# A change to a kernel

A Trainium2 kernel in raw Bass. Each change is traced through the code before it is run; then its result is given, and at the end why.

## The inputs

The reference program's inputs, by name, type and shape:

~~~text
L0_attn_encodings: float32 [32, 256, 128]
L0_attn_attn_W: float32 [128, 384]
L0_attn_attn_b: float32 [384]
L0_attn_out_W: float32 [128, 128]
L0_attn_out_b: float32 [128]
L0_ffn_Wg: float32 [8, 128]
L0_ffn_W1: float32 [8, 512, 128]
L0_ffn_b1: float32 [8, 512]
L0_ffn_W2: float32 [8, 128, 512]
L0_ffn_b2: float32 [8, 128]
L1_attn_W_qkv: float32 [384, 128]
L1_ffn_shared_up: float32 [512, 128]
L1_ffn_shared_gate: float32 [512, 128]
L1_ffn_shared_down: float32 [128, 512]
L1_ffn_routed_up: float32 [7, 512, 128]
L1_ffn_routed_gate: float32 [7, 512, 128]
L1_ffn_routed_down: float32 [7, 128, 512]
L1_ffn_router_w: float32 [7, 128]
~~~

## The kernel

This version passes the check below. Parts that the changes do not touch are left out, as marked.

~~~python
from contextlib import ExitStack
import numpy as np
import concourse.bass as bass
from concourse import mybir
from concourse.alu_op_type import AluOpType as ALU
F32 = mybir.dt.float32
F32R = mybir.dt.float32r
BF16 = mybir.dt.bfloat16
I32 = mybir.dt.int32
ACT = mybir.ActivationFunctionType
AX = mybir.AxisListType
P = 128
D = 128
BATCH, SEQ = 32, 256
TOKENS = BATCH * SEQ
TILES = TOKENS // P
GROUP = 4
# ... lines 18 to 23 stand in the diff
TOP = 2
FT = 256
NT0, NT1 = ((TOP * TOKENS + e * (FT - 1)) // FT for e in (E0, E1))
ROWS = FT * (NT0 + 1)
# ... lines 28 to 34 stand in the diff
    c = np.zeros((P, C_ALL), np.float32)
    c[:, C_ID:C_ID + P] = np.eye(P)
# ... lines 37 to 49 stand in the diff
        self.experts, self.tiles = experts, tiles
        self.weight = [sb(f"weight{k}", [P, TILES], F32) for k in range(TOP)]
        self.slot = [sb(f"slot{k}", [P, TILES], I32) for k in range(TOP)]
        self.expert_of_tile = sb("expert_of_tile", [1, tiles], I32)
def weighted_add(nc, x, tile, got, weight):
    at = x[:, bass.ds(tile, 1), :].squeeze(1)
    return nc.vector.scalar_tensor_tensor(at, got, weight[:, bass.ds(tile, 1)], at, ALU.mult, ALU.add)
def norm_and_route(nc, layer, x, xn, xnT, const, const_bf, gateT, routing, gated_softmax, background,
                   x_in=None, const_loaded=None, const_bf_set=None, results=None):
    E = routing.experts
    ident = const[:, C_ID:C_ID + P]
    with ExitStack() as ctx:
        sb = lambda n, s, d=F32: ctx.enter_context(nc.sbuf_tensor(f"{layer}_{n}", s, d))
        pb = lambda n, s, d=F32: ctx.enter_context(nc.psum_tensor(f"{layer}_{n}", s, d))
        sem = lambda n: ctx.enter_context(nc.semaphore(f"{layer}_{n}"))
# ... lines 65 to 79 left out
        xn_kept = [sem(f"xn_kept{i}") for i in range(2)]
        xnT_kept = [sem(f"xnT_kept{i}") for i in range(2)]
        group_in = [sem(f"group_in{i}") for i in range(2)]
# ... lines 83 to 86 left out
        half_added, added, moments_ready, stats_ready, xn_ready, turned_ready, xnT_ready = (
            sem(n) for n in ("half_added", "added", "moments_ready", "stats_ready", "xn_ready", "turned_ready", "xnT_ready"))
        logit_ready, logit_read, hits_ready, counts_ready = (sem(n) for n in ("logit_ready", "logit_read", "hits_ready", "counts_ready"))
        exp_asked, exp_ready, chain = (sem(n) for n in ("exp_asked", "exp_ready", "chain"))
        var_ready, root_ready = sem("var_ready"), sem("root_ready")
        block = ctx.enter_context(nc.Block())
        def wait(eng, semaphore, value):
            if not isinstance(value, int) or value > 0:
                eng.wait_ge(semaphore, value)
# ... lines 96 to 104 left out
        def _(dve):
# ... lines 106 to 122 left out
            def moments(g, i):
# ... lines 124 to 129 left out
                nc.vector.tensor_tensor(dmean[i][:], m_even, m_odd, ALU.subtract).then_inc(moments_ready, 1)
                nc.vector.tensor_tensor(var[i][:], q_even, q_odd, ALU.add).then_inc(moments_ready, 1)
                dve.wait_ge(moments_ready, 5 * g + 3)
                nc.vector.tensor_tensor(dmean[i][:], dmean[i][:], dmean[i][:], ALU.mult).then_inc(moments_ready, 1)
                nc.vector.tensor_scalar(var[i][:], var[i][:], 1.0 / D, EPS, ALU.mult, ALU.add).then_inc(moments_ready, 1)
                dve.wait_ge(moments_ready, 5 * g + 5)
                nc.vector.scalar_tensor_tensor(var[i][:], dmean[i][:], 0.25, var[i][:], ALU.mult, ALU.add).then_inc(var_ready, 1)
# ... lines 137 to 233 left out
        def _(pool):
# ... lines 235 to 245 left out
            else:
                for t in range(TILES):
# ... lines 248 to 250 left out
                    for k in range(TOP):
                        at = bass.IndirectOffsetOnAxis(ap=results[1].slot[k][:, t:t + 1], axis=0)
# ... lines 253 to 255 left out
        def _(act):
            def normalise(g, i, turn):
# ... lines 258 to 260 left out
                for t in range(GROUP):
                    last = nc.scalar.activation(xn_now[i][:, t:t + 1, :], x[:, bass.ds(GROUP * g + t, 1), :], ACT.Identity,
                                                bias=shift[i][:, t:t + 1], scale=rstd[i][:, t:t + 1])
# ... lines 264 to 340 left out
def expert_tiles(nc, layer, tiles, const, packs, gated, routed, rows_in, rows_out, routing, x=None, xnT=None, out=None):
    ident = const[:, C_ID:C_ID + P]
    W = pack_cols(gated)
    S = FT // P
    with ExitStack() as ctx:
        sb = lambda n, s, d=F32: ctx.enter_context(nc.sbuf_tensor(f"{layer}_{n}", s, d))
        pb = lambda n, s, d=F32: ctx.enter_context(nc.psum_tensor(f"{layer}_{n}", s, d))
        sem = lambda n: ctx.enter_context(nc.semaphore(f"{layer}_{n}"))
        pack = [sb(f"pack{i}", [P, W]) for i in range(UNROLL if routed else 1)]
        tok = [sb(f"tok{i}", [P, S, D]) for i in range(UNROLL)] if routed else None
        xT = [sb(f"xT{i}", [P, FT]) for i in range(2)]
# ... lines 352 to 400 left out
        def _(pe):
# ... lines 402 to 408 left out
            def hidden(tile):
# ... lines 410 to 415 left out
                for half in range(2):
# ... lines 417 to 422 left out
                    for k, bank in enumerate(into):
                        for c in range(2):
                            o = k * HID + (2 * half + c) * P
                            last = nc.tensor.matmul(bank[:, c, :], wp(j)[:, o:o + P], src, start=(c == 0), stop=(c == 1),
                                                    skip_group_check=True)
# ... lines 428 to 478 left out
        def _(dve):
            def take_turned(tile):
# ... lines 481 to 484 left out
                nc.vector.tensor_copy(xT[j % 2][:], turned[:]).then_inc(xT_ready, 1)
            def multiply(tile):
                i, j = tile.i, tile.place
                dve.wait_ge(y_ready, START + i - 1)
                for half in range(2):
                    dve.wait_ge(hid_ready, START + 4 * i + 2 * half + 2)
                    dve.wait_ge(silu_ready, 2 * i + half + 1)
                    nc.vector.tensor_tensor(hT[j % 2][:, 2 * half:2 * half + 2, :], hid_ps[2 * half + 1][:], silu[half][:],
                                            ALU.mult).then_inc(hT_ready, 1)
            def take_y(tile):
                i, j = tile.i, tile.place
                dve.wait_ge(y_ready, START + i + 1)
                if not routed:
                    at = x[:, bass.ds(S * i, S), :]
                    nc.vector.tensor_tensor(at, at, y_ps[j % 2][:], ALU.add).then_inc(y_kept, 1)
# ... lines 500 to 511 left out
                else:
                    b = 2 * HID + CH
                    bias = wp(j)[:, b:b + D].unsqueeze(1).to_broadcast([P, S, D])
                    nc.vector.tensor_tensor(y[j % NY][:], y_ps[j % 2][:], bias, ALU.add).then_inc(y_kept, 1)
# ... lines 516 to 534 left out
        def _(pool):
            for i in range(tiles if not routed else 0):
                if i >= UNROLL:
                    pool.wait_ge(added, i - UNROLL + 1)
                for s in range(S):
                    for k in range(TOP):
                        at = bass.IndirectOffsetOnAxis(ap=routing.slot[k][:, S * i + s:S * i + s + 1], axis=0)
                        nc.gpsimd.indirect_dma_start(got[i % UNROLL][s][k][:], None, rows_out, at).then_inc(gathered[i % UNROLL], 16)
def scatter_of(nc, xn, rows, routing, scattered):
    def scatter(pool, first, end):
        for t in range(first, end):
            for k in range(TOP):
                at = bass.IndirectOffsetOnAxis(ap=routing.slot[k][:, t:t + 1], axis=0)
                nc.gpsimd.indirect_dma_start(rows, at, xn[:, t, :], None).then_inc(scattered, 16)
# ... lines 549 to 555 stand in the diff
    causal = const_bf[:, C_MB:C_MB + P].unsqueeze(1).to_broadcast([P, 2, P])
    with ExitStack() as ctx:
# ... lines 558 to 572 stand in the diff
        inv = sb("inv", [P, H])
        o_tok = [sb(f"o_tok{i}", [P, H, HS]) for i in range(2)]
# ... lines 575 to 588 stand in the diff
            sem(n) for n in ("a_ready", "b_ready", "exp_a", "exp_b", "probs_ready", "weighed", "oT_ready"))
        back_filled, inv_ready, otok_ready, cols_filled, cols_ready, out_filled, out_taken, x_added = (
            sem(n) for n in ("back_filled", "inv_ready", "otok_ready", "cols_filled", "cols_ready", "out_filled", "out_taken",
                             "x_added"))
        zero_set, constants_set = sem("zero_set"), sem("constants_set")
        block = ctx.enter_context(nc.Block())
        def wait(eng, semaphore, value):
            if not isinstance(value, int) or value > 0:
                eng.wait_ge(semaphore, value)
        def steps(eng, step):
            step(0, 0, "A")
# ... lines 600 to 602 left out
                step(2 * r + 3, 1, "ABCD")
                step(2 * r + 4, 0, "ABCD")
            step(BATCH - 1, 1, "ABCD")
            step(BATCH, 0, "BCD")
            step(BATCH + 1, 1, "CD")
# ... lines 608 to 680 stand in the diff
                if g == 0:
                    wait(pe, out_taken, s)
                if g == 2:
                    pe.wait_ge(oT_ready, 2 * s + 1)
                at = (g % 2) * SEQ
                for m in range(HM):
                    nc.tensor.matmul(bank_m[2][32 * m:32 * m + 32, at:at + SEQ], v_ones[p][:, 0, HM * g + m, :], probs_a[g % 2][:, m, :],
                                     start=True, stop=False, skip_group_check=True)
                for m in range(HM):
                    last = nc.tensor.matmul(bank_m[2][32 * m:32 * m + 32, at + P:at + SEQ], v_ones[p][:, 1, HM * g + m, :],
                                            probs_b[g % 2][:, m, :], start=False, stop=True, skip_group_check=True)
                last.then_inc(weighed, 1)
# ... lines 693 to 699 left out
            def to_columns(s):
                pe.wait_ge(otok_ready, 2 * s + 2)
                for t in range(2):
                    last = nc.tensor.transpose(bank_m[2][:, t * P:(t + 1) * P], o_tok[t][:].rearrange("p h d -> p (h d)"), ident)
                last.then_inc(cols_filled, 1)
            def project_out(s):
                pe.wait_ge(cols_ready, s + 1)
                for t in range(2):
                    last = nc.tensor.matmul(bank_m[2][:, t * D:(t + 1) * D], o_cols[:, t * P:(t + 1) * P], w_out[:],
                                            start=(t == 0), stop=(t == 1), skip_group_check=True)
                last.then_inc(out_filled, 1)
            def step(t, p, stages):
                a, b, c, d = (t - i for i in range(4))
# ... lines 713 to 748 stand in the diff
            pe.wait_ge(constants_set, 1)
            steps(pe, step)
        @block.sync
        def _(sp):
            def load(s, p):
                wait(sp, v_filled, s - 1)
                sp.dma_start(xT[p][:], xnT[:, bass.ds(s * SEQ, SEQ)]).then_inc(xT_in[p], 16)
            for s in range(2):
                load(s, s)
            with sp.Fori(0, BATCH // 2 - 1) as r:
                for p in range(2):
                    load(2 * r + (2 + p), p)
            for p in range(2):
# ... lines 762 to 785 stand in the diff
                                     ACT.Copy).then_inc(oT_ready, 1)
            def keep_cols(s):
                act.wait_ge(cols_filled, s + 1)
                nc.scalar.activation(o_cols[:], bank_m[2][:, 0:SEQ], ACT.Copy).then_inc(cols_ready, 1)
# ... lines 790 to 834 stand in the diff
                for u in range(first, end):
                    t, h = u // 2 % 2, HM * (u // 4) + 2 * (u % 2)
                    dve.wait_ge(s_ready, 16 * s + u + 1)
                    nc.vector.reduce_max(maxima[:, t, h:h + 2], bank_s[u % 2][:, :, 0:(t + 1) * P], AX.X).then_inc(max_ready, 1)
            def split_maxima(s):
                dve.wait_ge(max_ready, 16 * (s + 1))
                wait(dve, max_turned, 2 * s)
                high, low = (minus_max[:, :, :, a, :].rearrange("p t g m -> p (t g) m") for a in range(2))
                src = maxima[:].rearrange("p t (g m) -> p (t g) m", m=HM)
                nc.vector.tensor_scalar(high, src, -1.0, None, ALU.mult).then_inc(minus_high, 1)
                dve.wait_ge(minus_high, s + 1)
                nc.vector.scalar_tensor_tensor(low, src, -1.0, high, ALU.mult, ALU.subtract).then_inc(minus_ready, 1)
            def normalise(s, t):
                dve.wait_ge(back_filled, 2 * s + t + 1)
                heads = bank_m[2][:].rearrange("p (h c) -> p h c", c=32)
                nc.vector.reciprocal(inv[:], heads[:, :, HS]).then_inc(inv_ready, 1)
                dve.wait_ge(inv_ready, 2 * s + t + 1)
                nc.vector.tensor_tensor(o_tok[t][:], heads[:, :, 0:HS], inv[:].unsqueeze(2).to_broadcast([P, H, HS]),
                                        ALU.mult).then_inc(otok_ready, 1)
            def add_out(s):
                dve.wait_ge(out_filled, s + 1)
                nc.vector.tensor_tensor(with_bias[:], bank_m[2][:, 0:2 * D].rearrange("p (t d) -> p t d", t=2),
                                        b_out[:].unsqueeze(1).to_broadcast([P, 2, D]), ALU.add).then_inc(out_taken, 1)
                dve.wait_ge(out_taken, s + 1)
                at = x[:, bass.ds(2 * s, 2), :]
                nc.vector.tensor_tensor(at, at, with_bias[:], ALU.add).then_inc(x_added, 1)
            def step(t, p, stages):
                a, b, c, d = (t - i for i in range(4))
                A, B, C, D_ = (n in stages for n in "ABCD")
# ... lines 864 to 886 stand in the diff
            last.then_inc(constants_set, 1)
            dve.wait_ge(constants_set, 1)
# ... lines 889 to 904 stand in the diff
                for half in range(2):
                    if t > 1:
# ... lines 907 to 913 stand in the diff
def attention(nc, x, xnT, const, w_q, w_k, w_v, scatter, scattered_all):
    ident = const[:, C_ID:C_ID + P]
    with ExitStack() as ctx:
        sb = lambda n, s, d=F32: ctx.enter_context(nc.sbuf_tensor(f"att1_{n}", s, d))
        pb = lambda n, s, d=F32: ctx.enter_context(nc.psum_tensor(f"att1_{n}", s, d))
        sem = lambda n: ctx.enter_context(nc.semaphore(f"att1_{n}"))
        xT = [sb(f"xT{i}", [P, SEQ]) for i in range(2)]
        qT, kT = sb("qT", [P, SEQ]), sb("kT", [P, SEQ])
        v = [sb(f"v{i}", [P, 2, D]) for i in range(2)]
# ... lines 923 to 930 left out
        xT_in = [sem(f"xT_in{i}") for i in range(2)]
        names = ("qk_ready", "qk_taken", "v_ready", "v_taken", "s_ready", "top_ready", "minus_ready", "probs_ready",
                 "turned_ready", "probsT_ready", "o_ready", "inv_ready", "x_added")
        (qk_ready, qk_taken, v_ready, v_taken, s_ready, top_ready, minus_ready, probs_ready,
         turned_ready, probsT_ready, o_ready, inv_ready, x_added) = (sem(n) for n in names)
        block = ctx.enter_context(nc.Block())
        def wait(eng, semaphore, value):
            if not isinstance(value, int) or value > 0:
                eng.wait_ge(semaphore, value)
# ... lines 940 to 947 left out
        def _(pe):
            def project(s, p):
                pe.wait_ge(xT_in[p], 8 * (s - p) + 16)
                wait(pe, qk_taken, 2 * s)
                for which, w in enumerate((w_q, w_k)):
                    last = nc.tensor.matmul(qk_ps[:, which, :], w[:], xT[p][:], start=(which == 0), stop=(which == 1),
                                            skip_group_check=True)
                last.then_inc(qk_ready, 1)
            def project_v(s, p):
                wait(pe, v_taken, s)
                for t in range(2):
                    last = nc.tensor.matmul(v_ps[:, t, :], xT[p][:, t * P:(t + 1) * P], w_v[:], start=(t == 0), stop=(t == 1),
                                            skip_group_check=True)
                last.then_inc(v_ready, 1)
            def scores(s, p):
                pe.wait_ge(qk_taken, 2 * s + 2)
                wait(pe, probs_ready, 2 * s - 2)
                for t in range(2):
                    last = nc.tensor.matmul(s_ps[p][:, t, :], qT[:, t * P:(t + 1) * P], kT[:], start=(t == 0), stop=(t == 1),
                                            skip_group_check=True)
                last.then_inc(s_ready, 1)
            def turn(s, p):
                pe.wait_ge(probs_ready, 2 * s + 2)
                wait(pe, probsT_ready, s)
# ... lines 972 to 975 left out
            def weigh(s, p):
                pe.wait_ge(probsT_ready, s + 1)
                pe.wait_ge(v_taken, s + 1)
                wait(pe, x_added, s)
                for t in range(2):
                    for k in range(2):
                        last = nc.tensor.matmul(o_ps[:, t, :], probsT[:, k, t, :], v[p][:, k, :], start=(k == 0), stop=(k == 1))
                last.then_inc(o_ready, 1)
# ... lines 984 to 998 left out
        def _(sp):
            def load(s, p):
                wait(sp, v_ready, s - 1)
# ... lines 1002 to 1010 left out
        def _(act):
# ... lines 1012 to 1016 left out
            def exponentials(s, p):
                act.wait_ge(minus_ready, s + 1)
                wait(act, turned_ready, s - 1)
                wait(act, x_added, s - 1)
                for t in range(2):
                    nc.scalar.activation(probs[p][:, t, :], s_ps[p][:, t, :], ACT.Exp, bias=minus_top[p][:, t:t + 1],
                                         accum_out=total[p][:, t:t + 1]).then_inc(probs_ready, 1)
# ... lines 1024 to 1038 left out
        def _(dve):
            def take_v(s, p):
                dve.wait_ge(v_ready, s + 1)
                wait(dve, o_ready, s - 1)
                nc.vector.tensor_copy(v[p][:], v_ps[:]).then_inc(v_taken, 1)
            def maxima(s, p):
# ... lines 1045 to 1047 left out
                wait(dve, probs_ready, 2 * s - 2)
                nc.vector.tensor_scalar(minus_top[p][:], top[:], -1.0, None, ALU.mult).then_inc(minus_ready, 1)
            def add_out(s, p):
                dve.wait_ge(probs_ready, 2 * s + 2)
                wait(dve, x_added, s)
                nc.vector.reciprocal(inv[:], total[p][:]).then_inc(inv_ready, 1)
                dve.wait_ge(inv_ready, s + 1)
                dve.wait_ge(o_ready, s + 1)
                for t in range(2):
                    at = x[:, bass.ds(2 * s + t, 1), :].squeeze(1)
                    last = nc.vector.scalar_tensor_tensor(at, o_ps[:, t, :], inv[:, t:t + 1], at, ALU.mult, ALU.add)
                last.then_inc(x_added, 1)
# ... lines 1060 to 1073 left out
def program(nc, x_in, constants, gate0, gate1, att0, att1, packs0, packs1, out):
    rows_in, rows_out = (nc.dram_tensor(n, [rows, D], F32, kind="Internal").ap() for n, rows in (("rows_in", ROWS), ("rows_out", FT * NT0)))
    with ExitStack() as ctx:
        def sb(name, shape, dt=F32):
            return ctx.enter_context(nc.sbuf_tensor(name, shape, dt))
        x, xn, xnT = sb("x", [P, TILES, D]), sb("xn", [P, TILES, D]), sb("xnT", [P, TOKENS])
        const = sb("const", [P, C_ALL])
        const_bf = sb("const_bf", [P, C_REV], BF16)
        gates = [sb("gate0", [P, E0]), sb("gate1", [P, E1])]
        routing = [Routing(ctx, nc, f"routing{l}", e, n) for l, (e, n) in enumerate(((E0, NT0), (E1, NT1)))]
        const_in, const_bf_set, zero_set, rows_zeroed = (
            ctx.enter_context(nc.semaphore(n)) for n in ("const_in", "const_bf_set", "zero_set", "rows_zeroed"))
# ... lines 1086 to 1097 left out
        with ExitStack() as layer:
            parts = [layer.enter_context(nc.sbuf_tensor(f"att0_w{i}", list(a.shape), F32)) for i, a in enumerate(att0)]
            with nc.sbuf_tensor("zero", [P, ZEROED], F32) as zero:
                def prepare(pool, groups_ready, all_groups):
                    nc.gpsimd.memset(zero[:], 0.0).then_inc(zero_set, 1)
                    pool.wait_ge(*const_loaded)
                    nc.gpsimd.tensor_copy(const_bf[:], const[:, 0:C_REV]).then_inc(const_bf_set, 1)
                    load_weights(pool, 0, parts, att0)
                    pool.wait_ge(zero_set, 1)
# ... lines 1107 to 1114 left out
        with ExitStack() as layer:
# ... lines 1116 to 1118 left out
            attention(nc, x, xnT, const, *parts, *scatters[1])
        expert_tiles(nc, "experts1", NT1, const, packs1[0:E1], True, True, rows_in, rows_out, routing[1])
        expert_tiles(nc, "shared", TOKENS // FT, const, packs1[E1:E1 + 1], True, False, None, rows_out, routing[1],
                     x=x, xnT=xnT, out=out)
def kernel(L0_attn_encodings, L0_attn_attn_W, L0_attn_attn_b, L0_attn_out_W, L0_attn_out_b, L0_ffn_Wg, L0_ffn_W1, L0_ffn_b1,
           L0_ffn_W2, L0_ffn_b2, L1_attn_W_qkv, L1_ffn_shared_up, L1_ffn_shared_gate, L1_ffn_shared_down, L1_ffn_routed_up,
           L1_ffn_routed_gate, L1_ffn_routed_down, L1_ffn_router_w):
    import concourse.bacc as bacc
    from concourse.bass_utils import run_bass_kernel_spmd
# ... lines 1128 to 1140 stand in the diff
    packs0 = np.concatenate([host(L0_ffn_W1).transpose(0, 2, 1), down_rows(host(L0_ffn_W2)),
                             host(L0_ffn_b1).reshape(E, CH, P).transpose(0, 2, 1),
                             np.broadcast_to(host(L0_ffn_b2)[:, None], (E, P, D))], 2)
    experts = lambda routed, shared: np.concatenate([host(routed), host(shared)[None]])
    packs1 = np.concatenate([experts(L1_ffn_routed_gate, L1_ffn_shared_gate).transpose(0, 2, 1),
                             experts(L1_ffn_routed_up, L1_ffn_shared_up).transpose(0, 2, 1),
                             down_rows(experts(L1_ffn_routed_down, L1_ffn_shared_down))], 2)
    arrays = {"x": host(L0_attn_encodings).reshape(TOKENS, D), "constants": shape_constants(), "gate0": host(L0_ffn_Wg).T,
              "gate1": host(L1_ffn_router_w).T, "packs0": packs0, "packs1": packs1}
    arrays |= {f"att0_{i}": a for i, a in enumerate(att0)} | {f"att1_{i}": a for i, a in enumerate(att1)}
# ... lines 1151 to 1158 left out
~~~

## The check

Each version is built for the chip and then run in the instruction-level simulator with its race detector on. The run must end, and the outputs must be finite and agree with the reference within bounds. A version can fail by a data race, a semaphore race, a deadlock, NaN or inf, wrong values, a read of memory that it has not written, or a refusal by the build. The simulator fills memory that was never written with NaN and refuses most reads of bytes that still belong to an earlier tile.

## Change 1, to the kernel above

~~~diff
--- before.py
+++ after.py
@@ -18,6 +18,7 @@
 GROUPS = TILES // GROUP
 H, HS = 16, D // 16
 HG, HM = 4, 4
+MAX_ROW = 96
 HID = 512
 CH = HID // P
 E0, E1 = 8, 7
@@ -28,7 +29,7 @@
 ZEROED = 16 * P
 NEG = -1.0e30
 EPS = 1e-5
-C_ID, C_TRI, C_ONE, C_MB, C_RM, C_SEL, C_REV, C_TB = 0, 128, 256, 384, 512, 516, 1028, 1036
+C_ID, C_TRI, C_ONE, C_MB, C_RM, C_REV, C_TB = 0, 128, 256, 384, 512, 520, 528
 C_ALL = C_TB + NT0
 def shape_constants():
     p = np.arange(P)
@@ -37,13 +38,19 @@
     c[:, C_TRI:C_TRI + P] = p[:, None] < p[None, :]
     c[:, C_ONE:C_ONE + P] = 1.0
     c[:, C_MB:C_MB + P] = np.where(p[None, :] > p[:, None], NEG, 0.0)
-    c[:, C_RM:C_RM + HM] = (p[:, None] % 32) // HS == np.arange(HM)[None]
-    for m in range(HM):
-        c[m, C_SEL + m * P:C_SEL + (m + 1) * P] = 1.0
-        c[HM + m, C_SEL + m * P:C_SEL + (m + 1) * P] = 1.0
+    c[:, C_RM:C_RM + HM] = np.where(p[:, None] < MAX_ROW, p[:, None] % 32 // HS, (p[:, None] - MAX_ROW) % HM) == np.arange(HM)[None]
+    c[:, C_RM + HM] = (p >= MAX_ROW) & (p < MAX_ROW + 2 * HM)
     c[:, C_REV:C_REV + 8] = 8 - np.arange(8)
     c[:, C_TB:C_TB + NT0] = FT * np.arange(NT0)
     return c
+def half_selectors():
+    sel = np.zeros((P, 2, 2, HG, P), np.float32)
+    for which, low_part in enumerate((2, 1)):
+        for part in range(3):
+            for g in range(HG):
+                for n in range(HM * HS):
+                    sel[HM * HS * g + n, which, int(part == low_part), g, 32 * part + n] = 1.0
+    return sel.reshape(P, -1)
 class Routing:
     def __init__(self, ctx, nc, name, experts, tiles):
         sb = lambda n, s, d: ctx.enter_context(nc.sbuf_tensor(f"{name}_{n}", s, d))
@@ -549,7 +556,7 @@
     def wait_for_all(pool):
         pool.wait_ge(scattered, 16 * TOP * TILES)
     return scatter, wait_for_all
-def causal_attention(nc, x, xnT, const, const_bf, w_q, w_k, w_v, b_qk, b_v, w_out, b_out, scatter,
+def causal_attention(nc, x, xnT, const, const_bf, w_q, w_k, w_v, b_qk, b_v, w_out, b_out, selectors, scatter,
                      scattered_all):
     ident = const[:, C_ID:C_ID + P]
     ident_bf = const_bf[:, C_ID:C_ID + P]
@@ -558,15 +565,16 @@
         sb = lambda n, s, d=F32: ctx.enter_context(nc.sbuf_tensor(f"att_{n}", s, d))
         pb = lambda n, s, d=F32: ctx.enter_context(nc.psum_tensor(f"att_{n}", s, d))
         sem = lambda n: ctx.enter_context(nc.semaphore(f"att_{n}"))
+        select = sb("select", [P, 2, 2, HG, P], F32R)
         xT = [sb(f"xT{i}", [P, SEQ]) for i in range(2)]
-        full = [sb(f"{n}_full", [P, HG, SEQ]) for n in "qk"]
-        q_rows = sb("q_rows", [P, HG, SEQ], F32R)
-        q_member = [sb(f"q_member{i}", [P, HG, HM, SEQ], F32R) for i in range(2)]
-        k_rows = [sb(f"k_rows{i}", [P, HG, SEQ], F32R) for i in range(2)]
+        full = sb("full", [P, 2, SEQ])
+        high, low = (sb(n, [P, 2, SEQ], F32R) for n in ("high", "low"))
+        q_rows = [sb(f"q_rows{i}", [P, HG, SEQ], F32R) for i in range(2)]
+        k_rows = sb("k_rows", [P, HG, SEQ])
+        k_member = [sb(f"k_member{i}", [P, HG, HM, SEQ], F32R) for i in range(2)]
         v_ones = [sb(f"v_ones{i}", [P, 2, H, 32]) for i in range(2)]
         maxima = sb("maxima", [P, 2, H])
         minus_max = sb("minus_max", [P, 2, HG, 2, HM], BF16)
-        max_rows = sb("max_rows", [P, HG, SEQ], BF16)
         probs_a = [sb(f"probs_a{i}", [P, HM, SEQ]) for i in range(2)]
         probs_b = [sb(f"probs_b{i}", [P, HM, P]) for i in range(2)]
         oT = sb("oT", [P, HG, SEQ])
@@ -575,14 +583,13 @@
         o_cols = sb("o_cols", [P, SEQ])
         with_bias = sb("with_bias", [P, 2, D])
         bank_s = [pb(f"bank_s{i}", [P, 2, SEQ]) for i in range(2)]
-        bank_a = pb("bank_a", [P, HM, SEQ])
-        bank_b = pb("bank_b", [P, HM, P])
+        bank_a = [pb(f"bank_a{i}", [P, 2, SEQ]) for i in range(2)]
+        bank_b = pb("bank_b", [P, 2, SEQ])
         bank_m = [pb(f"bank_m{i}", [P, 512]) for i in range(3)]
         xT_in = [sem(f"xT_in{i}") for i in range(2)]
-        q_filled, q_biased, q_high, q_halves, q_ready = (
-            sem(n) for n in ("q_filled", "q_biased", "q_high", "q_halves", "q_ready"))
-        k_filled, k_biased, k_high, k_halves, v_filled, v_ready = (
-            sem(n) for n in ("k_filled", "k_biased", "k_high", "k_halves", "v_filled", "v_ready"))
+        qk_filled, qk_biased, high_set, halves, stack_q, stack_k, q_ready, k_kept, k_ready, v_filled, v_ready = (
+            sem(n) for n in ("qk_filled", "qk_biased", "high_set", "halves", "stack_q", "stack_k", "q_ready", "k_kept",
+                             "k_ready", "v_filled", "v_ready"))
         s_ready, max_ready, minus_high, minus_ready, max_turned, rows_ready = (
             sem(n) for n in ("s_ready", "max_ready", "minus_high", "minus_ready", "max_turned", "rows_ready"))
         a_ready, b_ready, exp_a, exp_b, probs_ready, weighed, oT_ready = (
@@ -608,73 +615,73 @@
             step(BATCH + 2, 0, "D")
         @block.tensor
         def _(pe):
-            def project_q(s, p, half):
+            def project_qk(s, p):
                 pe.wait_ge(xT_in[p], 8 * (s - p) + 16)
-                wait(pe, rows_ready, 2 * s - 3 + half)
+                wait(pe, rows_ready, 2 * s - 3)
+                for which, w in enumerate((w_q, w_k)):
+                    last = nc.tensor.matmul(bank_m[0][:, which * SEQ:(which + 1) * SEQ], w[:], xT[p][:],
+                                            start=(which == 0), stop=(which == 1), skip_group_check=True)
+                last.then_inc(qk_filled, 1)
+            def stack(s, which, half):
+                if half == 0:
+                    pe.wait_ge(halves, 2 * s + 1 + which)
+                    if which == 1:
+                        wait(pe, v_ready, s)
+                else:
+                    pe.wait_ge((q_ready, k_kept)[which], 2 * s + 1)
                 for g in range(2):
-                    last = nc.tensor.matmul(bank_m[half][:, g * SEQ:(g + 1) * SEQ], w_q[:, (2 * half + g) * P:(2 * half + g + 1) * P],
-                                            xT[p][:], start=(g == 0), stop=(g == 1), skip_group_check=True)
-                last.then_inc(q_filled, 1)
-            def project_k(s, p, half):
-                pe.wait_ge(q_biased, 2 * s + 1 + half)
-                for g in range(2):
-                    last = nc.tensor.matmul(bank_m[half][:, g * SEQ:(g + 1) * SEQ], w_k[:, (2 * half + g) * P:(2 * half + g + 1) * P],
-                                            xT[p][:], start=(g == 0), stop=(g == 1), skip_group_check=True)
-                last.then_inc(k_filled, 1)
-            def bank_left(s, half, stages):
-                if "A" in stages:
-                    pe.wait_ge(k_biased, 2 * s + 3 + half)
-                else:
-                    pe.wait_ge(rows_ready, 2 * s - 1 + half)
-            def project_v(s, p, stages):
-                bank_left(s, 0, stages)
+                    for n, part in enumerate((high, low)):
+                        last = nc.tensor.matmul(bank_m[which][:, g * SEQ:(g + 1) * SEQ], select[:, which, n, 2 * half + g, :],
+                                                part[:, which, :], start=(g + n == 0), stop=(g + n == 2), skip_group_check=True)
+                last.then_inc((stack_q, stack_k)[which], 1)
+            def project_v(s, p):
+                wait(pe, rows_ready, 2 * s)
                 for t in range(2):
-                    last = nc.tensor.matmul(bank_m[0][:, t * D:(t + 1) * D], xT[p][:, t * P:(t + 1) * P], w_v[:],
+                    last = nc.tensor.matmul(bank_m[1][:, t * D:(t + 1) * D], xT[p][:, t * P:(t + 1) * P], w_v[:],
                                             start=(t == 0), stop=(t == 1), skip_group_check=True)
                 last.then_inc(v_filled, 1)
             def scores(s, p, first, end):
                 for u in range(first, end):
                     g, t, pair = u // 4, u // 2 % 2, u % 2
                     if u % 8 == 0:
-                        pe.wait_ge(q_ready, 2 * HM * s + HM * (u // 8 + 1))
-                        pe.wait_ge(k_halves, 2 * s + u // 8 + 1)
+                        pe.wait_ge(q_ready, 2 * s + u // 8 + 1)
+                        pe.wait_ge(k_ready, 2 * HM * s + HM * (u // 8 + 1))
                     bank = bank_s[u % 2]
                     wait(pe, max_ready, 16 * s + (u - 1))
                     for k in range(2):
-                        nc.tensor.matmul(bank[:, k, :], q_member[p][:, g, 2 * pair + k, t * P:(t + 1) * P], k_rows[p][:, g, :],
+                        nc.tensor.matmul(bank[:, k, :], q_rows[p][:, g, t * P:(t + 1) * P], k_member[p][:, g, 2 * pair + k, :],
                                          start=(k == 0), stop=False, skip_group_check=True)
                     nc.tensor.matmul(bank[:, :, t * P:(t + 1) * P], ident_bf, causal,
                                      start=False, stop=True, skip_group_check=True).then_inc(s_ready, 1)
             def turn_maxima(s, half, stages):
                 pe.wait_ge(minus_ready, s + 1)
-                if half == 0:
+                if "A" in stages:
+                    pe.wait_ge((q_ready, k_kept)[half], 2 * s + 4)
+                elif half == 0:
+                    pe.wait_ge(rows_ready, 2 * s - 1)
+                else:
                     pe.wait_ge(v_ready, s + 1)
-                else:
-                    bank_left(s, 1, stages)
                 for g in range(2):
                     for t in range(2):
-                        last = nc.tensor.matmul(bank_m[half][0:2 * HM, g * SEQ + t * P:g * SEQ + (t + 1) * P],
+                        last = nc.tensor.matmul(bank_m[half][MAX_ROW:MAX_ROW + 2 * HM, g * SEQ + t * P:g * SEQ + (t + 1) * P],
                                                 minus_max[:, t, 2 * half + g, :, :].rearrange("p a m -> p (a m)"), ident_bf,
                                                 start=(g + t == 0), stop=(g + t == 2), skip_group_check=True)
                 last.then_inc(max_turned, 1)
-            def shifted(s, p, g):
-                if g == 0:
+            def shifted(s, p, g, pair):
+                n = 2 * g + pair
+                if n == 0:
+                    pe.wait_ge(rows_ready, 2 * s + 1)
+                if n == 4:
                     pe.wait_ge(rows_ready, 2 * s + 2)
-                wait(pe, exp_a, 4 * s + g)
-                for m in range(HM):
-                    nc.tensor.matmul(bank_a[:, m, :], k_rows[p][:, g, 0:P], q_member[p][:, g, m, :],
-                                     start=(m % 2 == 0), stop=False, skip_group_check=True)
-                for m in range(HM):
-                    last = nc.tensor.matmul(bank_a[:, m, :], const_bf[:, C_SEL + m * P:C_SEL + (m + 1) * P], max_rows[:, g, :],
-                                            start=False, stop=True, skip_group_check=True)
+                wait(pe, exp_a, 8 * s + n - 1)
+                for k in range(2):
+                    last = nc.tensor.matmul(bank_a[pair][:, k, :], k_member[p][:, g, 2 * pair + k, 0:P], q_rows[p][:, g, :],
+                                            start=(k == 0), stop=(k == 1), skip_group_check=True)
                 last.then_inc(a_ready, 1)
-                wait(pe, exp_b, 4 * s + g)
-                for m in range(0, HM, 2):
-                    nc.tensor.matmul(bank_b[:, m:m + 2, :], k_rows[p][:, g, P:2 * P], q_member[p][:, g, m:m + 2, P:2 * P],
-                                     start=(m == 0), stop=False, skip_group_check=True)
-                for m in range(HM):
-                    last = nc.tensor.matmul(bank_b[:, m, :], const_bf[:, C_SEL + m * P:C_SEL + (m + 1) * P], max_rows[:, g, P:2 * P],
-                                            start=False, stop=True, skip_group_check=True)
+                wait(pe, exp_b, 8 * s + n)
+                for k in range(2):
+                    last = nc.tensor.matmul(bank_b[:, k, :], k_member[p][:, g, 2 * pair + k, P:2 * P], q_rows[p][:, g, :],
+                                            start=(k == 0), stop=(k == 1), skip_group_check=True)
                 last.then_inc(b_ready, 1)
             def weigh(s, p, g):
                 pe.wait_ge(probs_ready, 8 * s + 2 * g + 2)
@@ -713,36 +720,41 @@
                 A, B, C, D_ = (n in stages for n in "ABCD")
                 q = 1 - p
                 if B: scores(b, q, 0, 2)
-                if A: project_q(a, p, 0)
                 if D_: turn_back(d, 0)
+                if A: project_qk(a, p)
                 if B: scores(b, q, 2, 3)
-                if C: shifted(c, p, 0)
+                if C: shifted(c, p, 0, 0)
                 if B: scores(b, q, 3, 4)
                 if D_: turn_back(d, 1)
+                if C: shifted(c, p, 0, 1)
                 if B: scores(b, q, 4, 5)
-                if A: project_q(a, p, 1)
+                if B: project_v(b, q)
+                if D_: to_columns(d)
                 if B: scores(b, q, 5, 6)
-                if D_: to_columns(d)
+                if C: shifted(c, p, 1, 0)
                 if B: scores(b, q, 6, 7)
-                if C: shifted(c, p, 1)
+                if D_: project_out(d)
+                if C: shifted(c, p, 1, 1)
                 if B: scores(b, q, 7, 8)
-                if D_: project_out(d)
+                if A: stack(a, 0, 0)
+                if C: weigh(c, p, 0)
                 if B: scores(b, q, 8, 9)
-                if A: project_k(a, p, 0)
+                if A: stack(a, 1, 0)
+                if C: shifted(c, p, 2, 0)
                 if B: scores(b, q, 9, 10)
-                if C: weigh(c, p, 0)
+                if C: weigh(c, p, 1)
                 if B: scores(b, q, 10, 11)
-                if C: shifted(c, p, 2)
+                if C: shifted(c, p, 2, 1)
                 if B: scores(b, q, 11, 12)
-                if C: weigh(c, p, 1)
-                if A: project_k(a, p, 1)
+                if C: shifted(c, p, 3, 0)
                 if B: scores(b, q, 12, 13)
-                if B: project_v(b, q, stages)
+                if A: stack(a, 0, 1)
                 if B: scores(b, q, 13, 14)
-                if C: shifted(c, p, 3)
+                if C: shifted(c, p, 3, 1)
                 if B: scores(b, q, 14, 15)
+                if A: stack(a, 1, 1)
+                if B: scores(b, q, 15, 16)
                 if C: weigh(c, p, 2)
-                if B: scores(b, q, 15, 16)
                 if C: weigh(c, p, 3)
                 for half in range(2):
                     if B: turn_maxima(b, half, stages)
@@ -762,24 +774,30 @@
                 sp.wait_ge(xT_in[p], 8 * BATCH)
         @block.scalar
         def _(act):
-            def add_bias(s, which, half):
-                act.wait_ge((q_filled, k_filled)[which], 2 * s + half + 1)
-                wait(act, (q_halves, k_halves)[which], 2 * s - 1 + half)
-                for g in range(2):
-                    grp = 2 * half + g
-                    last = nc.scalar.activation(full[which][:, grp, :], bank_m[half][:, g * SEQ:(g + 1) * SEQ], ACT.Identity,
-                                                bias=b_qk[:, HG * which + grp:HG * which + grp + 1])
-                last.then_inc((q_biased, k_biased)[which], 1)
-            def exponentials(s, g):
-                act.wait_ge(a_ready, 4 * s + g + 1)
+            def add_bias(s):
+                act.wait_ge(qk_filled, s + 1)
+                wait(act, halves, 2 * s)
+                for which in range(2):
+                    nc.scalar.activation(full[:, which, :], bank_m[0][:, which * SEQ:(which + 1) * SEQ], ACT.Identity,
+                                         bias=b_qk[:, which:which + 1]).then_inc(qk_biased, 1)
+            def keep_k(s, half):
+                act.wait_ge(stack_k, 2 * s + half + 1)
+                wait(act, k_ready, 2 * HM * s - HM + HM * half)
+                nc.scalar.activation(k_rows[:, 2 * half:2 * half + 2, :], bank_m[1][:].rearrange("p (g q) -> p g q", g=2),
+                                     ACT.Identity, bias=const[:, C_RM + HM:C_RM + HM + 1]).then_inc(k_kept, 1)
+            def exponentials(s, g, pair):
+                n = 2 * g + pair
+                act.wait_ge(a_ready, 8 * s + n + 1)
                 wait(act, weighed, 4 * s + (g - 1))
-                nc.scalar.activation(probs_a[g % 2][:], bank_a[:], ACT.Exp, scale=HS ** -0.5).then_inc(exp_a, 1)
-                act.wait_ge(b_ready, 4 * s + g + 1)
-                nc.scalar.activation(probs_b[g % 2][:], bank_b[:], ACT.Exp, scale=HS ** -0.5).then_inc(exp_b, 1)
-            def keep_maxima(s, half):
+                two = slice(2 * pair, 2 * pair + 2)
+                nc.scalar.activation(probs_a[g % 2][:, two, :], bank_a[pair][:], ACT.Exp, scale=HS ** -0.5).then_inc(exp_a, 1)
+                act.wait_ge(b_ready, 8 * s + n + 1)
+                nc.scalar.activation(probs_b[g % 2][:, two, :], bank_b[:, :, P:2 * P], ACT.Exp, scale=HS ** -0.5).then_inc(exp_b, 1)
+            def keep_maxima(s, p, half):
                 act.wait_ge(max_turned, 2 * s + half + 1)
-                nc.scalar.activation(max_rows[0:2 * HM, 2 * half:2 * half + 2, :],
-                                     bank_m[half][0:2 * HM, :].rearrange("p (g q) -> p g q", g=2), ACT.Copy).then_inc(rows_ready, 1)
+                at = slice(MAX_ROW, MAX_ROW + 2 * HM)
+                nc.scalar.activation(q_rows[p][at, 2 * half:2 * half + 2, :], bank_m[half][at, :].rearrange("p (g q) -> p g q", g=2),
+                                     ACT.Copy).then_inc(rows_ready, 1)
             def keep_oT(s, half):
                 act.wait_ge(weighed, 4 * s + 2 * half + 2)
                 nc.scalar.activation(oT[:, 2 * half:2 * half + 2, :], bank_m[2][:].rearrange("p (g q) -> p g q", g=2),
@@ -790,45 +808,44 @@
             def step(t, p, stages):
                 a, b, c, d = (t - i for i in range(4))
                 A, B, C, D_ = (n in stages for n in "ABCD")
-                if A: add_bias(a, 0, 0)
-                if C: exponentials(c, 0)
-                if A: add_bias(a, 0, 1)
+                q = 1 - p
+                if A: add_bias(a)
+                if C: exponentials(c, 0, 0)
+                if C: exponentials(c, 0, 1)
                 if D_: keep_cols(d)
-                if C: exponentials(c, 1)
-                if A: add_bias(a, 1, 0)
-                if C: exponentials(c, 2)
+                if C: exponentials(c, 1, 0)
+                if C: exponentials(c, 1, 1)
+                if A: keep_k(a, 0)
+                if C: exponentials(c, 2, 0)
                 if C: keep_oT(c, 0)
-                if A: add_bias(a, 1, 1)
-                if C: exponentials(c, 3)
+                if C: exponentials(c, 2, 1)
+                if C: exponentials(c, 3, 0)
+                if C: exponentials(c, 3, 1)
+                if A: keep_k(a, 1)
                 if C: keep_oT(c, 1)
                 for half in range(2):
-                    if B: keep_maxima(b, half)
+                    if B: keep_maxima(b, q, half)
             steps(act, step)
         @block.vector
         def _(dve):
-            def split_q(s, half):
-                of = slice(2 * half, 2 * half + 2)
-                dve.wait_ge(q_biased, 2 * s + half + 1)
-                wait(dve, q_ready, 2 * HM * s - HM + HM * half)
-                nc.vector.tensor_copy(q_rows[:, of, :], full[0][:, of, :]).then_inc(q_high, 1)
-                dve.wait_ge(q_high, 2 * s + half + 1)
-                low = slice(64, 128)
-                nc.vector.tensor_tensor(q_rows[low, of, :], full[0][low, of, :], q_rows[low, of, :].bitcast(F32),
-                                        ALU.subtract).then_inc(q_halves, 1)
-            def split_k(s, p, half):
-                of = slice(2 * half, 2 * half + 2)
-                dve.wait_ge(k_biased, 2 * s + half + 1)
-                wait(dve, b_ready, 4 * s - 6 + 2 * half)
-                nc.vector.tensor_copy(k_rows[p][:, of, :], full[1][:, of, :]).then_inc(k_high, 1)
-                dve.wait_ge(k_high, 2 * s + half + 1)
-                for low in (slice(32, 64), slice(96, 128)):
-                    last = nc.vector.tensor_tensor(k_rows[p][low, of, :], full[1][low, of, :], k_rows[p][low, of, :].bitcast(F32),
-                                                   ALU.subtract)
-                last.then_inc(k_halves, 1)
+            def split(s):
+                for which in range(2):
+                    dve.wait_ge(qk_biased, 2 * s + which + 1)
+                    wait(dve, (stack_q, stack_k)[which], 2 * s)
+                    nc.vector.tensor_copy(high[:, which, :], full[:, which, :]).then_inc(high_set, 1)
+                for which in range(2):
+                    dve.wait_ge(high_set, 2 * s + which + 1)
+                    nc.vector.tensor_tensor(low[:, which, :], full[:, which, :], high[:, which, :].bitcast(F32),
+                                            ALU.subtract).then_inc(halves, 1)
+            def keep_q(s, p, half):
+                dve.wait_ge(stack_q, 2 * s + half + 1)
+                wait(dve, b_ready, 8 * s - 12 + 4 * half)
+                nc.vector.tensor_copy(q_rows[p][:, 2 * half:2 * half + 2, :],
+                                      bank_m[0][:].rearrange("p (g q) -> p g q", g=2)).then_inc(q_ready, 1)
             def keep_v(s, p):
                 dve.wait_ge(v_filled, s + 1)
                 wait(dve, weighed, 4 * s - 4)
-                nc.vector.tensor_tensor(v_ones[p][:, :, :, 0:HS], bank_m[0][:, 0:2 * D].rearrange("p (t h d) -> p t h d", t=2, h=H),
+                nc.vector.tensor_tensor(v_ones[p][:, :, :, 0:HS], bank_m[1][:, 0:2 * D].rearrange("p (t h d) -> p t h d", t=2, h=H),
                                         b_v[:].rearrange("p (h d) -> p h d", h=H).unsqueeze(1).to_broadcast([P, 2, H, HS]),
                                         ALU.add).then_inc(v_ready, 1)
             def reduce(s, first, end):
@@ -864,23 +881,22 @@
                 q = 1 - p
                 if B: reduce(b, 0, 2)
                 if D_: normalise(d, 0)
+                if A: split(a)
                 if B: reduce(b, 2, 4)
-                if A: split_q(a, 0)
                 if D_: normalise(d, 1)
-                if B: reduce(b, 4, 7)
-                if A: split_q(a, 1)
+                if B: reduce(b, 4, 5)
+                if B: keep_v(b, q)
+                if B: reduce(b, 5, 7)
+                if D_: add_out(d)
                 if B: reduce(b, 7, 8)
-                if D_: add_out(d)
-                if B: reduce(b, 8, 11)
-                if A: split_k(a, p, 0)
-                if B: reduce(b, 11, 13)
-                if B: keep_v(b, q)
+                if A: keep_q(a, p, 0)
+                if B: reduce(b, 8, 13)
+                if A: keep_q(a, p, 1)
                 if B: reduce(b, 13, 16)
                 if B: split_maxima(b)
-                if A: split_k(a, p, 1)
             for p in range(2):
                 nc.vector.memset(v_ones[p][:], 0.0)
-            nc.vector.memset(max_rows[:], 0.0).then_inc(zero_set, 1)
+            nc.vector.tensor_copy(select[:].rearrange("p a b g r -> p (a b g r)"), selectors[:]).then_inc(zero_set, 1)
             dve.wait_ge(zero_set, 1)
             for p in range(2):
                 last = nc.vector.memset(v_ones[p][:, :, :, HS:HS + 1], 1.0)
@@ -889,16 +905,16 @@
             steps(dve, step)
         @block.gpsimd
         def _(pool):
-            def member_queries(s, half):
+            def member_keys(s, half):
                 of = slice(2 * half, 2 * half + 2)
-                pool.wait_ge(q_halves, 2 * s + half + 1)
-                wait(pool, b_ready, 4 * s - 6 + 2 * half)
+                pool.wait_ge(k_kept, 2 * s + half + 1)
+                wait(pool, b_ready, 8 * s - 12 + 4 * half)
                 for m in range(HM):
-                    nc.gpsimd.tensor_scalar(q_member[s % 2][:, of, m, :], q_rows[:, of, :].bitcast(F32),
-                                            const[:, C_RM + m:C_RM + m + 1], 1.0, ALU.mult, ALU.mult).then_inc(q_ready, 1)
+                    nc.gpsimd.tensor_scalar(k_member[s % 2][:, of, m, :], k_rows[:, of, :],
+                                            const[:, C_RM + m:C_RM + m + 1], 1.0, ALU.mult, ALU.mult).then_inc(k_ready, 1)
             def keep_causal(s, g):
                 for ready, block_of in ((exp_a, probs_a[g % 2][:, :, 0:P]), (exp_b, probs_b[g % 2][:])):
-                    pool.wait_ge(ready, 4 * s + g + 1)
+                    pool.wait_ge(ready, 8 * s + 2 * g + 2)
                     nc.gpsimd.affine_select(out=block_of, in_=block_of, pattern=[[0, HM], [1, P]], compare_op=ALU.is_ge,
                                             fill=0.0, base=0, channel_multiplier=-1).then_inc(probs_ready, 1)
             for t in range(BATCH + 2):
@@ -907,7 +923,7 @@
                         keep_causal(t - 2, 2 * half)
                         keep_causal(t - 2, 2 * half + 1)
                     if t < BATCH:
-                        member_queries(t, half)
+                        member_keys(t, half)
                 if t < BATCH:
                     scatter(pool, 2 * t, 2 * t + 2)
             scattered_all(pool)
@@ -1128,13 +1144,11 @@
     host = np.asarray
     def down_rows(w):
         return w.transpose(0, 2, 1).reshape(-1, CH, P, D).transpose(0, 2, 1, 3).reshape(-1, P, CH * D)
-    w = host(L0_attn_attn_W).reshape(D, HG, HM, 3, HS)
-    b = host(L0_attn_attn_b).reshape(HG, HM, 3, HS)
-    rows = lambda k: np.broadcast_to(w[:, :, None, :, k], (D, HG, 4, HM, HS)).reshape(D, HG * P)
-    bias = lambda k: np.broadcast_to(b[:, None, :, k], (HG, 4, HM, HS)).reshape(HG, P).T
+    w = host(L0_attn_attn_W).reshape(D, H, 3, HS)
+    b = host(L0_attn_attn_b).reshape(H, 3, HS)
     everywhere = lambda a: np.broadcast_to(a.reshape(1, -1), (P, a.size))
-    att0 = [rows(0), rows(1), w[:, :, :, 2].reshape(D, D), np.concatenate([bias(0), bias(1)], 1), everywhere(b[:, :, 2]),
-            host(L0_attn_out_W), everywhere(host(L0_attn_out_b))]
+    att0 = [*(w[:, :, k].reshape(D, D) for k in range(3)), b[:, 0:2].transpose(0, 2, 1).reshape(D, 2), everywhere(b[:, 2]),
+            host(L0_attn_out_W), everywhere(host(L0_attn_out_b)), half_selectors()]
     w1 = host(L1_attn_W_qkv)
     att1 = [w1[i * D:(i + 1) * D].T for i in range(3)]
     E = E0
~~~

### Trace

1. Hunks in order.
 - Constants: adds MAX_ROW=96, drops C_SEL, moves C_REV to 520 and C_TB to 528, adds a bias column at 516.
 - `half_selectors` is new, [128, 2048].
 - Signature and SBUF: `selectors`, `select`, `full`, `high`, `low`, `q_rows[2]`, `k_rows`, `k_member[2]`.
 - PSUM: `bank_a[2]`, `bank_b`. Semaphores: `qk_*`, `halves`, `stack_*`, `k_kept`, `k_ready`.
 - PE: `project_qk`, `stack`, `project_v` now in bank_m[1], new `scores`, `turn_maxima` at partition 96, `shifted` per pair, new step order.
 - ACT: `add_bias`, `keep_k`, per-pair exponentials, `keep_maxima` into q_rows.
 - DVE: `split`, `keep_q`, and `select` copied at the start. Pool: `member_keys`. Host: unreplicated weights.

2. Do the stacked rows give the right product? HM*HS=32, so group g selects feature rows 32g..32g+31 into 32*part+n. Q parts are high, high, low (`low_part` 2); K parts are high, low, high. The sum is hh+hl+lh. Rows 96..127 of the stack are exact zeros, since the selector is zero there. `keep_k` adds 1 at rows 96..103, the mask `(p-96)%HM==m` keeps m and m+4, and `minus_max` is laid out "a m". The values hold together.

3. Accumulation flags in `stack`: (g,n)=(0,0) starts, (0,1) adds, (1,0) finds clear bits and overwrites, (1,1) adds. That is the Trainium skill's PSUM idiom of first_mm only on the first matmul of the bank, with disjoint columns. `turn_maxima` writes 8 partitions from 96, one legal quadrant start. ACT reads and writes partitions 96:104.

4. PSUM: bank_s 2, bank_a 2, bank_b 1, bank_m 3 = 8 banks of 2 KiB, full but not over.

5. SBUF per partition. x, xn and xnT take 98304; const 599*4=2396; const_bf 1040; gates and routing about 2672. Parts: 3*512+8+3*512+8192=11272. The attention scratch is select 8192, xT 2048, full 2048, high/low 4096, q_rows 8192, k_rows 4096, k_member 32768, v_ones 8192, maxima pair 256, probs 12288, oT 4096, the rest 3136: 89408. The total is about 205092 against about 212,800, which fits among the visible tensors.

6. First reads. `select` is written by DVE before `zero_set`, DVE waits for it, and PE waits `constants_set`. That ordering is explicit. The DMA of the selectors is waited for in lines left out.

7. SBUF reuse. `add_bias(s)` waits `halves` 2s, so full is free. `split` waits `stack_q` and `stack_k` at 2s before high, and low follows both. `keep_q(s,p,1)` waits `b_ready` 8s-8, which is all of s-2. `member_keys` waits the same counts. `keep_k` waits `k_ready` 8(s-1)+4 for half 0, the last reader of that half. These close.

8. bank_m[0] in a middle step, t=10: `project_qk(10)` waits `rows_ready` 17, the read of sequence 8 half 0. The `turn_maxima(8,0)` before that read waited `q_ready` 20, the last keep_q of sequence 9. Ordered. In step 32 without A, `turn_maxima(31,0)` waits rows_ready 61, sequence 30 half 0. Ordered too.

9. bank_m[0] in the first trips. Step 0 has only A. PE issues project_qk(0), stack(0,0,0), stack(0,1,0), stack(0,0,1), stack(0,1,1). DVE's `keep_q(0,0,1)` waits `stack_q` 2, reads bank_m[0] and raises `q_ready` to 2. Step 0 has no turn_maxima, so the wait that protected the middle trip is absent. The next step, printed only in part, must carry A for sequence 1 and B for sequence 0. What does PE wait for before `project_qk(1)`?
 - `scores(0,0,0,2)`: u=0 waits q_ready 1 and k_ready 4; u=0 and u=1 have max_ready thresholds -1 and 0, which `wait` drops.
 - `project_qk(1)`: xT_in[1] at 16, and `wait(pe, rows_ready, 2*s-3)` = -1, dropped.

10. Could another chain imply q_ready 2? stack(0,1,1) waited k_kept 1, which comes from ACT after stack_k 1. k_ready 4 comes from Pool's `member_keys(0,0)`, needing k_kept 1 only. Neither follows DVE's second keep_q. The first DVE count past it is max_ready 1, needed by u=2, and `scores(b,q,2,3)` stands after `project_qk`. So PE writes bank_m[0] while DVE may still be reading the half-1 Q stack from it: same bytes, no edge. In the old order, the reader of bank_m[0] was add_bias, covered by k_halves 1 at u=0. The suspicion stands.

11. bank_m[1] likewise. `keep_k(0,1)` on ACT reads bank_m[1] after stack_k 2. In the AB step `project_v(0)` has `wait(pe, rows_ready, 0)`, dropped. PE has by then waited k_ready 4 (half 0 only) and max_ready 3 from DVE, whose instructions never wait on k_kept. k_kept 2 is implied only by k_ready 8 at u=8, after project_v. A second unordered read and write, at the first trip only: for s≥1 rows_ready 2s covers it.

12. Deadlock in a full step? stack(a,0,0) precedes scores u=8 and keep_q(a,0) precedes reduce u=8. stack(a,0,1) follows score u=12, and keep_q(a,1) follows reduce u=12. Its b_ready count needs shifted(3,1), which stands before score u=14 and needs max_ready only through u=11. keep_k(a,0) follows exponentials(1,1), whose shifted(1,1) is already issued by PE. No cycle is seen.

13. bank_m[2]: weigh(c,0) waits out_taken c and weigh(c,2) waits oT_ready 2c+1, unchanged. bank_a[pair] waits exp_a 8s+n-1, the previous use of that pair; bank_b waits exp_b 8s+n. Good.

14. Weighing: values, space and steady-state waits hold. The pipeline start lacks an order for project_qk(1) against keep_q(0,·,1), and next for project_v(0) against keep_k(0,1). The race detector should meet the bank_m[0] conflict first, independent of data. A pass would require it to judge only actual time overlap. The forecast is a data race.

Verdict before the run: it fails with a data race (chance of passing: 8 in 100).

### Result

The version failed with a data race.

~~~text
PsumBankConflict: PSUM bank conflict (core 0): PE WRITE(att_bank_m0) and the earlier DVE READ(att_bank_m0) both use PSUM bank 5, partitions 0-31, and nothing orders them: the earlier instruction is DVE instruction #325 and engine PE is only synchronized with DVE instructions through #324.
Prior Instruction I-2855 : DVE TensorCopy wait:S[att_stack_q]>=2 out=[dt.float32r@att_q_rows0_set+512:[[1024, 128], [1, 512]]] in=[dt.float32@att_bank_m0_set:[[512, 128], [1, 512]]]  update:S[att_q_ready]++1
Current Instruction I-935 :  PE Matmult wait:S[att_xT_in1]>=16 out=[dt.float32@att_bank_m0_set:[[512, 128], [1, 256]]] in=[dt.float32@att_xT1_set:[[256, 128], [1, 256]], dt.float32@att0_w0_set:[[128, 128], [1, 128]]] start_tensor_calc=True stop_tensor_calc=False tile_size=(128, 128) tile_position=(0, 0) 
~~~

## Trying a fix

Steps 9 and 10 found this. DVE #325 is `keep_q(0,0,1)`, raising `att_q_ready` to 2; PE knows only #324 when `project_qk(1)` writes `att_bank_m0`. It needs `q_ready` 2s. Step 11's twin, `project_v` against `keep_k` half 1, needs `k_kept` 2s+2.

~~~diff
--- before.py
+++ after.py
@@ -619,4 +619,5 @@
                 pe.wait_ge(xT_in[p], 8 * (s - p) + 16)
                 wait(pe, rows_ready, 2 * s - 3)
+                wait(pe, q_ready, 2 * s)
                 for which, w in enumerate((w_q, w_k)):
                     last = nc.tensor.matmul(bank_m[0][:, which * SEQ:(which + 1) * SEQ], w[:], xT[p][:],
@@ -637,4 +638,5 @@
             def project_v(s, p):
                 wait(pe, rows_ready, 2 * s)
+                pe.wait_ge(k_kept, 2 * s + 2)
                 for t in range(2):
                     last = nc.tensor.matmul(bank_m[1][:, t * D:(t + 1) * D], xT[p][:, t * P:(t + 1) * P], w_v[:],
~~~

Each wait names the last reader of its bank before the new write. Both readers stand in the previous step and need only PE work already issued, so no cycle appears. The next `q_ready` and `k_kept` increments follow stacks issued after these waits, so neither wait has a semaphore race. No memory is added. The remaining risk is an unordered access, or a value error in the stacked halves, that the early stop hid; the recounted waits make that modest. Chance of passing: 84 in 100.

The patched version passed the check.

The run confirms that the two waits together cure the race and keep the whole change; it was not run on a chip. Two phrases are false. "Step 11's twin" is already ordered (below), so it does not need `k_kept` 2s+2, and that wait adds no order. "Each wait names the last reader" holds for the first reuse; later it is `keep_maxima`. By the printed code, issuing `project_qk` after score u=2 would also order it, since that score waits `max_ready` 1; this was not run.

## Why change 1 failed

The Trainium skill's PSUM page gives the rule: two engines in one bank and quadrant at once collide, and the reader mostly gets wrong data. Before the change, `split_k(0, p, 0)` waited `k_biased` 1, and its count reached PE at u=0. On a chip the harm is possible if the two overlap; the work between them may hide it (not run).

The trace in hindsight. The forecast was right, and steps 9 and 10 decided it with the exact pair in the message.

Step 11 is false: "k_kept 2 is implied only by k_ready 8 at u=8". Score u=4, before `project_v(0)`, waits `max_ready` 3. DVE reaches that reduce after `split(1)`, which waits `qk_biased` 3. ACT raises that in `add_bias(1)`, queued behind `keep_k(0, 1)` on a strict FIFO. The call of this second step is left out; the chain rests on its running stages A and B, as step 9 assumes. Step 11's "never wait on k_kept" is literally true of DVE but misses this chain. Step 14 repeats the error with "next for project_v(0) against keep_k(0,1)".

For s≥1, `rows_ready` 2s comes from ACT behind `keep_k(s, 1)`. The `k_kept` wait in the patched version is therefore redundant; leaving it out was not run. The pass settles the space and deadlock doubts for the simulator.

To carry over. When a PSUM bank gets a new last reader in a software pipeline, recount the reuse wait for the first trips, where a threshold that is not positive disappears. Before calling any pair unordered, follow waits through the other engines' queues.
